# A change to a kernel

A Trainium2 kernel in raw Bass. Each change is traced through the code before it is run; then its result is given, and at the end why.

## The inputs

From the reference program:

~~~python
kernel_name = 'mk_conv_preact_d2_conv_nchw512_r2_ba38c7'
~~~

The reference program's inputs, by name, type and shape:

~~~text
x: float32 [4, 256, 32, 32]
L0_conv_ln_w: float32 [256]
L0_conv_ln_b: float32 [256]
L0_conv_q_w: float32 [256, 256]
L0_conv_k_w: float32 [256, 256]
L0_conv_v_w: float32 [256, 256]
L0_conv_o_w: float32 [256, 256]
L0_conv_W1: float32 [8, 32, 32]
L0_conv_b1: float32 [8, 1, 32]
L0_conv_ttt_ln_w: float32 [8, 32]
L0_conv_ttt_ln_b: float32 [8, 32]
L0_conv_lr_w: float32 [8, 1, 256]
L0_conv_lr_b: float32 [8, 1, 1]
L0_conv_tok_idx_delta: float32 [16]
L0_conv_post_w: float32 [256]
L0_conv_post_b: float32 [256]
L1_conv_W: float32 [256, 281]
L1_conv_bias: float32 [256]
~~~

## The kernel

This version passes the check below. Parts that the changes do not touch are left out, as marked.

~~~python
from contextlib import ExitStack
import numpy as np
import concourse.bass as bass
from concourse import mybir
F32 = mybir.dt.float32
ALU = mybir.AluOpType
ACT = mybir.ActivationFunctionType
AX = mybir.AxisListType
ds = bass.ds
P = 128
B, C, H, W_ = 4, 256, 32, 32
N = H * W_
NT = B * N
J = C // P
# ... lines 15 to 17 left out
BLK = 512
NBLK = NT // BLK
PER = N // BLK
# ... lines 21 to 28 left out
CONST = dict(ident=P, mean_c=P, mean_g=P, chunk_ones=P, emask=E, emask_k=E, causal=E * CS, inv_t=CS,
# ... lines 30 to 32 left out
def columns(widths):
    at, out = 0, {}
    for name, w in widths.items():
        out[name] = (at, w)
        at += w
    return out, at
CONST_AT, NCONST = columns(CONST)
PARAM_AT, NPARAM = columns(PARAM)
def build(nc, x, out, wq, wk, wv, wo, wlr, wx, ws, params, consts, rope):
    ctx = ExitStack()
    with ctx:
# ... lines 44 to 47 left out
        X = sb("X", [P, J, NT])
        KP = sb("KP", [P, J, NT])
        QP = sb("QP", [P, J, NT])
        TK = sb("TK", [P, J, 2, NT])
        TT, KN = TK[:, :, 0, :], TK[:, :, 1, :]
# ... lines 53 to 57 left out
        def pcol(name, i=0, n=1, rows=P):
            at = PARAM_AT[name][0] + i
            return par[0:rows, at:at + n]
# ... lines 61 to 88 left out
        class Carve:
            def __init__(self):
                self.at = 0
            def __call__(self, *dims):
                n = int(np.prod(dims))
                v = work[:, self.at:self.at + n]
                self.at += n
                assert self.at <= work.shape[1], self.at
# ... lines 97 to 101 left out
        PS = ctx.enter_context(nc.psum_tensor("PS", [P, 8, BLK], F32))
# ... lines 103 to 106 left out
        def ccol(name, i=0, n=None, rows=P):
            at, w = CONST_AT[name]
            n = w - i if n is None else n
            return cst[0:rows, at + i:at + i + n]
        ident, mean_c, mean_g = ccol("ident"), ccol("mean_c"), ccol("mean_g")
        def group_norm(block, src, tag, extra_vector=None, extra_loads=None, have_stats=False):
            s_bn, s_mv, s_g1, s_gc, s_dev, s_g2, s_var, s_sd, s_r, s_a = (
                sem(f"{tag}_{n}") for n in ("bn", "mv", "g1", "gc", "dev", "g2", "var", "sd", "r", "a"))
            s_in = [sem(f"{tag}_in{b}") for b in range(B)]
            s_par = sem(f"{tag}_par")
            st = stat.rearrange("p (b h j s) -> p b h j s", b=B, h=PER, s=6)
            @block.sync
            def _(sp):
# ... lines 120 to 122 left out
            def _(dve):
                for b in range(0 if have_stats else B):
                    for j in range(J):
                        if extra_loads:
                            dve.wait_ge(s_in[b], 16)
                        for h in range(PER):
                            nc.vector.bn_stats(
                                st[:, b, h, j, :],
                                src[:, j, b * N + h * BLK:b * N + (h + 1) * BLK]).then_inc(s_bn, 1)
                    if b == 0 and extra_vector:
                        extra_vector(dve, s_par)
                if not have_stats:
                    dve.wait_ge(s_bn, B * J * PER)
# ... lines 136 to 147 left out
                nc.vector.tensor_tensor(gdev, PS[:, 1, 0:B * J], g2[:, :, 1], ALU.add).then_inc(s_var, 1)
# ... lines 149 to 154 left out
            def _(pe):
# ... lines 156 to 162 left out
            def _(act):
# ... lines 164 to 171 left out
        sq = carve(J, BLK)
        sd = carve(P)
# ... lines 174 to 184 left out
        def first_loads(sp, s_in, s_par):
            sp.dma_start(X[:, :, 0:N], xv[:, :, 0, :]).then_inc(s_in[0], 16)
            sp.dma_start(par[:, :], params).then_inc(s_par, 16)
            sp.dma_start(cst[:, 0:FIRST], consts[:, 0:FIRST]).then_inc(s_par, 16)
            for b in range(1, B):
                sp.dma_start(X[:, :, b * N:(b + 1) * N], xv[:, :, b, :]).then_inc(s_in[b], 16)
# ... lines 191 to 198 left out
        with nc.Block() as block:
            s_d = sem("derive")
            def derive(dve, s_par):
# ... lines 202 to 212 left out
                link(nc.vector.tensor_tensor(tok, ccol("inv_t"), pcol("delta", 0, CS), ALU.add))
                link(nc.vector.tensor_scalar(tok, tok, 0.0, None, ALU.max))
                link(nc.vector.tensor_tensor(
                    amask.rearrange("p (e t) -> p e t", e=E),
                    ccol("causal").rearrange("p (e t) -> p e t", e=E),
                    tok.unsqueeze(1).broadcast_to([P, E, CS]), ALU.mult))
                link(nc.vector.tensor_scalar(amask, amask, -1.0, None, ALU.mult))
                link(nc.vector.tensor_scalar(upd_mask, ccol("emask"), tok[:, CS - 1:CS], -1.0,
                                             ALU.mult, ALU.mult))
                link(nc.vector.tensor_scalar(ones_blk[:, :], ccol("chunk_ones"), tok[:, CS - 1:CS], -1.0,
                                             ALU.mult, ALU.mult))
                w1 = pcol("w1", 0, J * HD).rearrange("p (j d) -> p j d", d=HD)
                link(nc.vector.tensor_reduce(gdev[:, 0:J], w1, AX.X, ALU.add))
                link(nc.vector.tensor_reduce(gdev[:, J:J + 1], pcol("b1_row", 0, HD), AX.X, ALU.add))
                link(nc.vector.scalar_tensor_tensor(
                    w0.rearrange("p (j d) -> p j d", d=HD),
                    gdev[:, 0:J].unsqueeze(2).broadcast_to([P, J, HD]), -1.0 / HD, w1, ALU.mult, ALU.add))
                link(nc.vector.scalar_tensor_tensor(
                    b0, gdev[:, J:J + 1].broadcast_to([P, HD]), -1.0 / HD, pcol("b1_row", 0, HD),
                    ALU.mult, ALU.add))
            @block.gpsimd
            def _(pool):
                pool.memset(eps5, EPS_GN).then_inc(s_k0, 1)
                pool.memset(eps6, EPS_IN).then_inc(s_k0, 1)
                pool.memset(one, 1.0).then_inc(s_k0, 1)
                pool.memset(wl, 0.0).then_inc(s_wl0, 1)
                pool.memset(pick[:, :, :], 0.0).then_inc(s_pick, 1)
                pool.wait_ge(s_pick, 1)
                for g in range(4):
                    pool.memset(pick[HD * g:HD * g + 1, g, :], 1.0).then_inc(s_pick, 1)
            group_norm(block, X, "gn1", derive, first_loads)
        swap = [(i + HD // 2) % HD for i in range(HD)]
        def blk_of(t, i):
# ... lines 246 to 252 stand in the diff
                return src[:, j, ds((i if at is None else at[i]) * BLK, BLK)]
            def act_a(act, i):
                for j in range(J):
                    scale(act, i, j).then_inc(q["in"], 1)
# ... lines 257 to 266 stand in the diff
                pool.wait_ge(q["sq"], there)
                if not first:
                    pool.wait_ge(q["var"], var)
                nc.gpsimd.tensor_tensor(sums[1], sq[:, 0, :], sq[:, 1, :], ALU.add).then_inc(q["addsq"], 1)
# ... lines 271 to 279 stand in the diff
                for j in range(J):
                    m = nc.tensor.matmul(PS[:, 0, :], mean_c, tile(i, j), start=(j == 0), stop=(j == J - 1))
                m.then_inc(q["mean"], 1)
            def dve_center(dve, i):
                dve.wait_ge(q["mean"], i + 1)
                for j in range(J):
                    nc.vector.tensor_tensor(tile(i, j), tile(i, j), PS[:, 0, :], ALU.subtract
                                            ).then_inc(q["xc"], 1)
            def act_square(act, i, first):
                if not first:
                    act.wait_ge(q["addsq" if sums else "var"], i + 0)
                for j in range(J):
                    act.wait_ge(s_k0, 2)
                    act.wait_ge(q["xc"], i * J + j + 1)
                    nc.scalar.activation(sq[:, j, :], tile(i, j), ACT.Square).then_inc(q["sq"], 1)
            def pe_var(pe, i, first):
                if not first:
                    pe.wait_ge(q["xh"], i * J)
                if sums:
                    pe.wait_ge(q["addsq"], i + 1)
                else:
                    pe.wait_ge(q["sq"], i * J + J)
                parts = (sums[1],) if sums else (sq[:, 0, :], sq[:, 1, :])
                for k, v in enumerate(parts):
                    for g in range(4):
                        m = nc.tensor.matmul(PS[HD * g:HD * g + HD, 1, 0:P], mean_c[:, 0:HD],
                                             v[:, g * P:(g + 1) * P], start=(k == 0),
                                             stop=(k == len(parts) - 1), skip_group_check=True)
                m.then_inc(q["var"], 1)
            def act_sd(act, i, first):
                act.wait_ge(q["var"], i + 1)
                if not first:
                    act.wait_ge(q["wide"], i + 0)
                nc.scalar.activation(sd, PS[:, 1, 0:P], ACT.Sqrt, bias=eps).then_inc(q["sd"], 1)
            def dve_invert(dve, i):
                dve.wait_ge(q["sd"], i + 1)
                nc.vector.reciprocal(sd, sd).then_inc(q["rs"], 1)
            def pe_widen(pe, i, first):
# ... lines 318 to 322 left out
                for g in range(4):
                    if spread_bank == 1:
                        m = nc.tensor.matmul(PS[:, 1, g * P:(g + 1) * P], pick[:, g, :], sd,
                                             start=True, stop=True, skip_group_check=True)
                    else:
                        rows = slice(HD * g, HD * g + HD)
                        m = nc.tensor.matmul(PS[:, spread_bank + g, 0:P], pick[rows, g, :], sd[rows, :],
                                             start=True, stop=True, skip_group_check=True)
                m.then_inc(q["wide"], 1)
            def dve_scale(dve, i):
                dve.wait_ge(q["wide"], i + 1)
                for j in range(J):
                    if spread_bank == 1:
                        nc.vector.tensor_tensor(tile(i, j), tile(i, j), PS[:, 1, :], ALU.mult
                                                ).then_inc(q["xh"], 1)
                    else:
                        quarters = tile(i, j).rearrange("p (g n) -> p g n", g=4)
                        nc.vector.tensor_tensor(quarters, quarters, PS[:, spread_bank:spread_bank + 4, 0:P],
                                                ALU.mult).then_inc(q["xh"], 1)
            def act_affine(act, i):
                for j in range(J):
                    act.wait_ge(s_k0, 2)
                    act.wait_ge(q["xh"], i * J + j + 1)
                    nc.scalar.activation(tile(i, j), tile(i, j), ACT.Identity, scale=pcol(w, j),
                                         bias=pcol(b, j)).then_inc(q["xn"], 1)
            return q, tile, act_a, pe_mean, dve_center, act_square, pe_var, act_sd, dve_invert, pe_widen, dve_scale, \
                act_affine, pool_sum, pool_sum_squares
        ga8 = sb("ga8", [P, 2, J, NBLK])
        def spread_gn(dve, s):
            for k, src in enumerate((gn_a, gn_c)):
                for j in range(J):
                    nc.vector.tensor_copy(
                        ga8[:, k, j, :].rearrange("p (b h) -> p b h", h=PER),
                        src.rearrange("p (b j) -> p b j", j=J)[:, :, j].unsqueeze(2).broadcast_to([P, B, PER])
                    ).then_inc(s, 1)
        s_sp, s_qperm = sem("gn_spread"), sem("qperm")
        with nc.Block() as block:
            q1, xt, act_a, pe_mean, dve_center, act_square, pe_var, act_sd, dve_invert, pe_widen, dve_scale, \
                act_affine, pool_sum, pool_sum_squares = \
                layer_norm("ln1", X, sq, sd, eps5, "ln_w", "ln_b",
                           lambda act, i, j: nc.scalar.activation(
                               X[:, j, ds(i * BLK, BLK)], X[:, j, ds(i * BLK, BLK)], ACT.Identity,
                               scale=ga8[:, 0, j, ds(i, 1)], bias=ga8[:, 1, j, ds(i, 1)]),
                           1, sums=(sum_x, sum_sq))
# ... lines 367 to 370 left out
            def rate_rows(i):
                if isinstance(i, int) and i == 0:
                    return lrt[:, 0:P]
                return X[:, 0, ds((i - 1) * BLK, P)]
            @block.sync
            def _(sp):
                def permute(i, first):
# ... lines 378 to 380 left out
                    for k in range(J):
                        for a2 in range(2):
                            for e in range(E):
                                a = 2 * k + a2
                                r = 2 * HD * a2 + HD * e
                                sp.dma_start(KN[HD * a:HD * a + HD, e, ds(i * BLK, BLK)],
                                             KP[r:r + HD, k, ds(i * BLK, BLK)]).then_inc(s_kperm, 16)
                permute(0, True)
                with sp.Fori(1, NBLK) as i:
                    permute(i, False)
                sp.wait_ge(s_kperm, NBLK * 128)
                sp.wait_ge(s_sp2, 16)
            @block.tensor
            def _(pe):
# ... lines 395 to 436 left out
                for i in range(1, NBLK):
                    body(i, False)
                pe.wait_ge(s_lr, NBLK)
                pe.wait_ge(q1["xh"], NBLK * J)
                for i in range(NBLK):
# ... lines 442 to 445 left out
                pe.wait_ge(q1["xc"], NBLK * J)
# ... lines 447 to 456 left out
            def _(dve):
                def rope_in(i, m, first):
# ... lines 459 to 462 left out
                    h = ds((i % PER) * BLK, BLK)
                    nc.vector.tensor_tensor(kc[:, t, :], PS[:, 2 + m, :], cosT[:, h], ALU.mult).then_inc(s_kc, 1)
                    nc.vector.stream_shuffle(ksw[:, t, :], PS[:, 2 + m, :], swap).then_inc(s_ksw, 1)
                def finish_target(i):
                    dve.wait_ge(s_kperm, i * 128 + 128)
                    for j in range(J):
                        dve.wait_ge(s_tt, i * J + j + 1)
                        nc.vector.scalar_tensor_tensor(TT[:, j, ds(i * BLK, BLK)], KN[:, j, ds(i * BLK, BLK)],
                                                       pcol("g", j), TT[:, j, ds(i * BLK, BLK)],
                                                       ALU.mult, ALU.add).then_inc(s_ttf, 1)
                def body(i, first):
# ... lines 474 to 477 left out
                    for m in range(2 * J):
                        rope_in(i, m, first)
                        if m == J - 1 and has(i, 1):
                            dve_scale(dve, i + 1)
# ... lines 482 to 492 left out
                dve_scale(dve, 0)
                body(0, True)
                with dve.Fori(1, NBLK - 2) as i:
                    body(i, False)
                body(NBLK - 2, False)
                body(NBLK - 1, False)
# ... lines 499 to 502 left out
                finish_target(NBLK - 1)
            @block.gpsimd
            def _(pool):
                def rope_out(i, m):
                    t = m % 2
                    dst = (KP if m < J else QP)[:, m % J, ds(i * BLK, BLK)]
                    h = ds((i % PER) * BLK, BLK)
# ... lines 510 to 515 left out
                    nc.gpsimd.tensor_tensor(dst, ksw[:, t, :], kc[:, t, :], ALU.add).then_inc(s_rope, 1)
# ... lines 517 to 529 left out
                with pool.Fori(0, NBLK - 3) as i:
                    body(i)
                for i in range(NBLK - 3, NBLK):
                    body(i)
            @block.scalar
            def _(act):
                def v_out(i, j):
                    act.wait_ge(s_proj, i * NPJ + 2 * J + j + 2)
                    nc.scalar.activation(TT[:, j, ds(i * BLK, BLK)], PS[:, 2 + 2 * J + j, :], ACT.Identity,
                                         scale=neg_g[:, j:j + 1], bias=bbg[:, j:j + 1]).then_inc(s_tt, 1)
# ... lines 540 to 543 left out
                def body(i):
# ... lines 545 to 550 left out
                    if has(i, 1):
                        act_affine(act, i + 1)
# ... lines 553 to 562 left out
                act_affine(act, 0)
                body(0)
                with act.Fori(1, NBLK - 3) as i:
                    body(i)
                for i in range(NBLK - 3, NBLK):
# ... lines 568 to 573 left out
                    ).then_inc(s_sig, 1)
        carve = Carve()
        KT2 = [carve(J * B, E, CS) for _ in range(2)]
        QT2 = [carve(J * B, E, CS) for _ in range(2)]
        R = [carve(J, B, HD + 2 * CS) for _ in range(2)]
        TKH = [carve(2, B, HD) for _ in range(2)]
        KHX = [carve(B, E, HD) for _ in range(2)]
        S1 = [carve(B * 2, CS) for _ in range(2)]
        AM = [carve(B, 2, E, CS) for _ in range(2)]
        Bs = [carve(B, HD) for _ in range(2)]
        Z1, ZC, PZ, TS, SQ, YL, YC, WX = (carve(B, HD) for _ in range(8))
        YY = carve(2, B, HD)
        GL = [carve(B, HD) for _ in range(2)]
        ZQ = [carve(B, HD) for _ in range(2)]
        SQQ, ZN, ZT = (carve(B, HD) for _ in range(3))
        ss, sz, ssq, sd1 = (carve(B) for _ in range(4))
        vq = [carve(2 * B) for _ in range(2)]
        var1, sdq = [v[:, 0:B] for v in vq], [v[:, B:2 * B] for v in vq]
        lead = carve(2, B)
        sums, cc = carve(2 * B), carve(2, B)
        def bc(v, n=HD):
            return v.unsqueeze(2).broadcast_to([P, v.shape[1], n])
        WB, BB, ZB, QB = 0, 2, (3, 4), (5, 6)
        ZW = HD + 2 * CS
        sq, sd = carve(J, BLK), carve(P)
        spare = KP[:, :, :].rearrange("p j n -> p (j n)")[:, 3 * J * (H + 2 * PAD) * W_:]
        wxt = spare[:, 0:J * C].rearrange("p (j c) -> p j c", j=J)
        wsw = spare[:, J * C:J * C + C]
        s_w2 = sem("w2")
        s_pre, s_wo, s_o, s_oc, s_x1, s_st2 = (sem(n) for n in ("pre", "wo", "o", "oc", "x1", "stats2"))
        ORDER = [i * PER + h for h in range(PER) for i in range(B)]
        s_xr = [sem(f"xr{b}") for b in range(B)]
        def gain(act, i, j):
# ... lines 607 to 615 stand in the diff
            q = {n: sem(f"scan_{n}") for n in names}
            def chunk(t, c):
                return t.rearrange("p j (b n) -> p (j b) n", b=B)[:, :, ds(c * CS, CS)]
            def past(c, n):
                return c >= n if isinstance(c, int) else n <= 4
            def run_chunks(eng, body):
                for c in range(4):
                    body(c, c % 2)
                with eng.Fori(2, NC // 2 - 2) as pair:
                    c = pair * 2
                    body(c, 0)
                    body(c + 1, 1)
                for c in range(NC - 4, NC):
                    body(c, c % 2)
            GAIN_AT, PRE_AT = NC // 2 + 8, NC - 8
            is_last = lambda c: isinstance(c, int) and c == NC - 1
            near_end = lambda c: isinstance(c, int) and c >= NC - 2
            @block.tensor
            def _(pe):
                for k in range(J):
                    nc.tensor.matmul(PS[:, WB + k, 0:B * HD].rearrange("p (b d) -> p b d", b=B), ident,
                                     w0[:, k * HD:(k + 1) * HD].unsqueeze(1).broadcast_to([P, B, HD]),
                                     start=True, stop=True, skip_group_check=True)
                nc.tensor.matmul(PS[:, BB, 0:B * HD].rearrange("p (b d) -> p b d", b=B), ident,
                                 b0.unsqueeze(1).broadcast_to([P, B, HD]), start=True, stop=True,
                                 skip_group_check=True).then_inc(q["init"], 1)
                def base(n, p, ready, state):
                    pe.wait_ge(q["init"], 1)
                    pe.wait_ge(q["kt2"], ready)
                    pe.wait_ge(q["qr"], ready)
                    pe.wait_ge(q["kr"], min(n + 1, NC - 1) if isinstance(n, int) else ready)
                    pe.wait_ge(q["wcopy"], state)
                    for b in range(B):
# ... lines 649 to 693 left out
                        update(o)
                        grads(HD, QB[o], o, 0).then_inc(q["attn"], 1)
                    else:
                        base(0, 0, 1, 1)
                    if not is_last(c):
                        base(c + 1, o, nxt, now)
                    pe.wait_ge(q["init"], 1)
                    pe.wait_ge(q["qt2"], now)
                    pe.wait_ge(q["wcopy"], now)
                    if past(c, 2):
                        pe.wait_ge(q["zq"], before)
                    for b in range(B):
                        for k in range(J):
                            for a2 in range(2):
                                r, a = 2 * HD * a2, 2 * k + a2
                                mm = nc.tensor.matmul(
                                    PS[HD * a:HD * a + HD, QB[p], b * HD:b * HD + HD],
                                    QT2[p][r:r + 64, k * B + b, :, :].rearrange("p e t -> p (e t)"),
                                    R[o][r:r + 64, k, b, 0:HD], start=(b == 0), stop=False,
                                    skip_group_check=True)
                    mm.then_inc(q["qbase"], 1)
                run_chunks(pe, body)
                pe_mean(pe, 0, True)
                pe.wait_ge(q["gl"], NC)
                pe.wait_ge(q["am"], NC)
                grads(HD, QB[1], 1, 0).then_inc(q["attn"], 1)
                def project(i, first):
                    if has(i, 2):
                        pe_mean(pe, i + 2, False)
                    if has(i, 1):
                        pe_var(pe, i + 1, False)
                    pe.wait_ge(q2["xn"], i * J + J)
                    for m in range(J):
# ... lines 727 to 733 stand in the diff
                        mm.then_inc(s_o, 1)
                pe.wait_ge(s_wo, 16)
                pe.wait_ge(q["bcopy"], NC)
                pe_mean(pe, 1, False)
                pe_var(pe, 0, True)
                pe_widen(pe, 0, True)
                for i in range(NBLK):
                    project(i, i == 0)
            @block.vector
            def _(dve):
                def rows_of(c, p):
                    if past(c, 2):
                        dve.wait_ge(q["khx"], c - 1)
                    nc.vector.transpose(
                        TKH[p].rearrange("p s b d -> p (s b d)"),
                        TK[:, :, :, :].rearrange("p e s (b n) -> p (s b) e n", b=B)[:, :, :, ds(c * CS, CS)]
                    ).then_inc(q["tkh"], 1)
                def out_rows(c, p):
                    dve.wait_ge(q["attn"], c + 1)
                    if past(c, 2):
                        dve.wait_ge(q["zn"], c - 1)
                    nc.vector.tensor_tensor(ZQ[p], PS[:, QB[p], 0:B * HD].rearrange("p (b d) -> p b d", b=B),
                                            Bs[p], ALU.add).then_inc(q["zq"], 1)
                def out_var(c):
                    dve.wait_ge(q["sqq"], c + 1)
                    nc.vector.tensor_reduce(ssq, SQQ, AX.X, ALU.add).then_inc(q["ssq"], 1)
                def out_r(c):
                    dve.wait_ge(q["sdq"], c + 1)
                    o = 1 - c % 2
                    nc.vector.reciprocal(sdq[o], sdq[o]).then_inc(q["rq"], 1)
                def out_turn(c):
                    dve.wait_ge(q["zn"], c + 1)
                    nc.vector.transpose(ZT.rearrange("p b d -> p (b d)"), ZN.rearrange("p b d -> p (b d)")
                                        ).then_inc(q["zt"], 1)
                def body(c, p):
# ... lines 769 to 774 left out
                    nc.vector.tensor_tensor(Z1, zb, Bs[1 - p] if past(c, 1) else Bs[0], ALU.add
# ... lines 776 to 779 left out
                    nc.vector.tensor_reduce(sz, Z1, AX.X, ALU.add).then_inc(q["sz"], 1)
                    dve.wait_ge(q["sq"], c + 1)
                    nc.vector.tensor_reduce(ss, SQ, AX.X, ALU.add).then_inc(q["ss"], 1)
                    dve.wait_ge(q["sz"], c + 1)
                    nc.vector.scalar_tensor_tensor(ZC, bc(sz), -1.0 / HD, Z1, ALU.mult, ALU.add
# ... lines 785 to 789 left out
                    dve.wait_ge(q["sd"], c + 1)
# ... lines 791 to 800 left out
                    nc.vector.tensor_tensor(YY[:, 0, :, :], PZ, TS, ALU.add).then_inc(q["y"], 1)
# ... lines 802 to 805 left out
                    nc.vector.tensor_reduce(sums, YY.rearrange("p s b d -> p (s b) d"), AX.X, ALU.add
                                            ).then_inc(q["m"], 1)
                    dve.wait_ge(q["m"], c + 1)
                    dve.wait_ge(q["u2"], c + 1)
                    nc.vector.scalar_tensor_tensor(
                        cc.rearrange("p s b -> p (s b)"), sums, -1.0 / HD,
                        lead.rearrange("p s b -> p (s b)"), ALU.mult, ALU.mult).then_inc(q["c"], 1)
                    dve.wait_ge(q["c"], c + 1)
                    nc.vector.tensor_tensor(WX, ZC, bc(cc[:, 1, :]), ALU.mult).then_inc(q["w"], 1)
                    dve.wait_ge(q["yl"], c + 1)
                    nc.vector.tensor_tensor(YC, YL, bc(cc[:, 0, :]), ALU.add).then_inc(q["yc"], 1)
                    dve.wait_ge(q["w"], c + 1)
                    dve.wait_ge(q["yc"], c + 1)
                    nc.vector.tensor_tensor(GL[p], WX, YC, ALU.add).then_inc(q["gl"], 1)
                    if not is_last(c):
                        rows_of(c + 1, 1 - p)
                    if past(c, 1):
                        out_rows(c - 1, 1 - p)
                rows_of(0, 0)
                for c in range(NC):
                    body(c, c % 2)
                dve_center(dve, 0)
                dve.wait_ge(q["ot"], NC - 4)
                out_turn(NC - 4)
                out_r(NC - 3)
                out_rows(NC - 1, 1)
                out_var(NC - 2)
                out_r(NC - 2)
                dve.wait_ge(q["ot"], NC - 3)
                out_turn(NC - 3)
                out_var(NC - 1)
                out_r(NC - 1)
                dve_invert(dve, 0)
                dve_center(dve, 1)
                dve.wait_ge(q["ot"], NC - 2)
                out_turn(NC - 2)
# ... lines 842 to 848 stand in the diff
                            stat.rearrange("p (k s) -> p k s", s=6)[:, ORDER[i] * J + m, :],
                            blk_of(KN[:, m, :], ORDER[i])).then_inc(s_st2, 1)
                dve_center(dve, 2)
                dve_invert(dve, 1)
                dve_scale(dve, 1)
                for i in range(1, NBLK - 2):
                    dve_center(dve, i + 2)
                    dve_invert(dve, i + 1)
                    statistics(i - 1)
                    dve_scale(dve, i + 1)
                dve_invert(dve, NBLK - 1)
                dve_scale(dve, NBLK - 1)
                for i in range(NBLK - 3, NBLK):
                    statistics(i)
            @block.gpsimd
            def _(pool):
                def blocks(c, p):
                    if past(c, 2):
                        pool.wait_ge(q["base"], c - 1)
                    nc.gpsimd.tensor_tensor(
                        KT2[p], chunk(KP, c).unsqueeze(2).broadcast_to([P, J * B, E, CS]),
                        ccol("emask_k").unsqueeze(1).unsqueeze(3).broadcast_to([P, J * B, E, CS]),
                        ALU.mult).then_inc(q["kt2"], 1)
                def queries(c, p):
                    if past(c, 2):
                        pool.wait_ge(q["base"], c - 1)
                    nc.gpsimd.tensor_copy(R[p].rearrange("p k b n -> p (k b) n")[:, :, HD:HD + CS],
                                          chunk(QP, c)).then_inc(q["qr"], 1)
                def masks(c, p):
                    pool.wait_ge(q["s1"], c + 1)
                    if past(c, 2):
                        pool.wait_ge(q["attn"], c - 1)
                    nc.gpsimd.tensor_tensor(
                        AM[p].rearrange("p b s e t -> p (b s) e t"),
                        S1[p].unsqueeze(2).broadcast_to([P, 2 * B, E, CS]),
                        mask2.rearrange("p (k e t) -> p k e t", e=E, t=CS), ALU.mult).then_inc(q["am"], 1)
                def out_norm(c, p):
                    if past(c, 1):
                        pool.wait_ge(q["zt"], c + 0)
                    nc.gpsimd.tensor_tensor(ZN, ZQ[p], bc(sdq[1 - p]), ALU.mult).then_inc(q["zn"], 1)
                def body(c, p):
                    if past(c, 1) and not is_last(c):
                        pool.wait_ge(q["p"], c + 1)
                        blocks(c + 1, 1 - p)
                    pool.wait_ge(q["r"], c + 1)
                    nc.gpsimd.tensor_tensor(lead[:, 0, :], var1[p], lrh[:, ds(c, 1), :].squeeze(1), ALU.mult
                                            ).then_inc(q["u"], 1)
                    pool.wait_ge(q["u"], c + 1)
                    nc.gpsimd.tensor_tensor(lead[:, 1, :], var1[p], lead[:, 0, :], ALU.mult).then_inc(q["u2"], 1)
                    pool.wait_ge(q["y"], c + 1)
# ... lines 899 to 904 stand in the diff
                    if not is_last(c):
                        masks(c + 1, 1 - p)
                    if not near_end(c):
                        queries(c + 2, p)
                for c in range(2):
                    blocks(c, c)
                    queries(c, c)
                masks(0, 0)
                def pre(i):
                    for j in range(J):
                        pool.wait_ge(q2["in"], i * J + j + 1)
# ... lines 916 to 927 stand in the diff
                    pool.wait_ge(q["rq"], c - NC + 4)
# ... lines 929 to 941 stand in the diff
                def state_w(p):
                    for k in range(J):
                        w = nc.scalar.activation(R[p][:, k, :, 0:HD], wb[:, k, :, :], ACT.Copy)
                    return w
                def state_b(p):
                    nc.scalar.activation(Bs[p], PS[:, BB, 0:B * HD].rearrange("p (b d) -> p b d", b=B),
                                         ACT.Copy).then_inc(q["bcopy"], 1)
                def khx(c, p):
                    act.wait_ge(q["tkh"], c + 1)
                    for e in range(E):
                        kx = nc.scalar.activation(KHX[p][:, :, e, :], TKH[p][:, 1, :, :], ACT.Copy,
                                                  scale=upd_mask[:, e:e + 1])
                    kx.then_inc(q["khx"], 1)
                def next_k(c, p):
                    if past(c, 2):
                        act.wait_ge(q["base"], c - 1)
                    nc.scalar.activation(R[p].rearrange("p k b n -> p (k b) n")[:, :, HD + CS:ZW],
                                         chunk(KP, c + 1), ACT.Copy).then_inc(q["kr"], 1)
                def qt2(c, p):
                    if past(c, 2):
                        act.wait_ge(q["qbase"], c - 1)
                    for e in range(E):
                        a = nc.scalar.activation(QT2[p][:, :, e, :], chunk(QP, c), ACT.Copy,
                                                 scale=ccol("emask_k", e, 1))
                    a.then_inc(q["qt2"], 1)
                def products(c, p):
                    act.wait_ge(q["base"], c + 1)
                    nc.scalar.activation(
                        S1[p].rearrange("p (b s) t -> p b (s t)", b=B),
                        PS[:, ZB[p], 0:B * ZW].rearrange("p (b n) -> p b n", b=B)[:, :, HD:ZW],
                        ACT.Identity, bias=one).then_inc(q["s1"], 1)
                def out_square(c, p):
                    act.wait_ge(q["zq"], c + 1)
                    nc.scalar.activation(SQQ, ZQ[p], ACT.Square).then_inc(q["sqq"], 1)
                def out_sd(c, p):
# ... lines 977 to 979 left out
                    nc.scalar.activation(sdq[1 - p], ssq, ACT.Sqrt, bias=eps6, scale=1.0 / HD).then_inc(q["sdq"], 1)
                def out_store(c):
                    act.wait_ge(q["zt"], c + 1)
                    nc.scalar.activation(
                        TT.rearrange("p e (b n) -> p e b n", b=B)[:, :, :, ds(c * CS, CS)],
                        ZT.rearrange("p b (e t) -> p e b t", e=E), ACT.Copy).then_inc(q["ot"], 1)
                def body(c, p):
                    act.wait_ge(q["z"], c + 1)
                    nc.scalar.activation(SQ, Z1, ACT.Square).then_inc(q["sq"], 1)
                    act.wait_ge(q["ss"], c + 1)
                    nc.scalar.activation(sd1, ss, ACT.Sqrt, bias=eps6, scale=1.0 / HD).then_inc(q["sd"], 1)
                    if past(c, 1):
                        act.wait_ge(q["u2"], c + 0)
                    nc.scalar.activation(var1[p], ss, ACT.Identity, bias=eps6, scale=1.0 / HD).then_inc(q["v"], 1)
                    if past(c, 1):
                        act.wait_ge(q["upd"], c + 0)
                        state_w(1 - p).then_inc(q["wcopy"], 1)
                        state_b(p)
                    if GAIN_AT <= c < GAIN_AT + B * J:
                        i, j = divmod(c - GAIN_AT, J)
                        act.wait_ge(q["ot"], NC // PER)
                        gain(act, i, j).then_inc(q2["in"], 1)
                    khx(c, p)
                    if not is_last(c):
                        products(c + 1, 1 - p)
                        qt2(c + 1, 1 - p)
                    if not isinstance(c, int) or c + 3 < NC:
                        next_k(c + 2, p)
                    if past(c, 2):
                        out_sd(c - 2, p)
                    if past(c, 1):
                        out_square(c - 1, 1 - p)
                    if past(c, 4):
                        out_store(c - 4)
                next_k(0, 0)
                next_k(1, 1)
                act.wait_ge(q["init"], 1)
                state_w(0)
                state_w(1).then_inc(q["wcopy"], 1)
                state_b(0)
                products(0, 0)
# ... lines 1021 to 1034 stand in the diff
                        act_square(act, i + 2, False)
                    if has(i, 4):
                        act_a(act, i + 4)
                    if has(i, 1):
                        act_affine(act, i + 1)
                act_square(act, 0, True)
                out_store(NC - 4)
                out_sd(NC - 2, 0)
                out_square(NC - 1, 1)
                out_store(NC - 3)
                out_sd(NC - 1, 1)
                act_sd(act, 0, True)
                out_store(NC - 2)
                act_square(act, 1, False)
                act_affine(act, 0)
                out_store(NC - 1)
# ... lines 1051 to 1057 stand in the diff
                    for a2 in range(2):
                        for e in range(E):
                            a = 2 * k + a2
                            r = 2 * HD * a2 + HD * e
                            sp.dma_start(X[HD * a:HD * a + HD, e, :], QP[r:r + HD, k, :]).then_inc(s_qperm, 16)
                sp.dma_start(wsm[:, :, :], wo).then_inc(s_wo, 16)
                sp.wait_ge(s_qperm, 16 * 2 * J * E)
                sp.wait_ge(q["tkh"], NC)
                for b in range(B):
                    sp.dma_start(KN[:, :, b * N:(b + 1) * N], xv[:, :, b, :]).then_inc(s_xr[b], 16)
                sp.wait_ge(q["qbase"], NC)
                sp.dma_start(wxt, wx).then_inc(s_w2, 16)
                for g in range(4):
                    sp.dma_start(wsw[HD * g:HD * g + S, :], ws).then_inc(s_w2, 16)
        with nc.Block() as block:
            group_norm(block, KN, "gn2", have_stats=True)
        flat = lambda t: t[:, :, :].rearrange("p j n -> p (j n)")
        NXP = J * XW * W_
        XP = [flat(KP)[:, s * NXP:(s + 1) * NXP].rearrange("p (j r x) -> p j r x", j=J, x=W_)
              for s in range(3)]
        NG = NRB * KS * XW
        GW = KS * W_
        G = flat(QP)[:, 0:NG]
        STAGES = [(NRB * KS, XW, 16, 20), (NRB * KS, 20, 8, 12), (NRB * KS, 12, 4, 8),
                  (NRB * KS, 8, 2, 6), (NRB * KS, 6, 1, KS)]
        FIRST_BIT = 2
        carve = Carve()
        DST, SRC = [], [G.rearrange("p (r w) -> p r w", w=XW)]
        at = [flat(QP), NG]
        for k, (r, w, _, kept) in enumerate(STAGES):
            n = r * kept
            if at[1] + n > J * NT:
                at = [TT[:, 0, :], 0]
            DST.append(at[0][:, at[1]:at[1] + n].rearrange("p (r w) -> p r w", w=kept))
            if k + 1 < len(STAGES):
                SRC.append(at[0][:, at[1]:at[1] + n].rearrange("p (r w) -> p r w", w=STAGES[k + 1][1]))
            at[1] += n
        TMP = [flat(X)[:, k * 2048:k * 2048 + r * kept].rearrange("p (r w) -> p r w", w=kept)
               for k, (r, w, _, kept) in zip((0, 1, 2, 0, 1), STAGES)]
        YB = [TT[:, 1, s * 2048:(s + 1) * 2048].rearrange("p (k n) -> p k n", k=PER * J)
# ... lines 1098 to 1101 left out
        DT = carve(PER, P)
        ov = out.rearrange("b (j p) n -> p j b n", p=P)
        with nc.Block() as block:
# ... lines 1105 to 1113 left out
            CV = PER * J
            CB = (2, 3, 6, 7)
            @block.sync
            def _(sp):
                def store(b, p, h):
                    if b == B - 1 and h == PER - 1:
# ... lines 1120 to 1122 left out
                    for o in range(J):
                        if b == B - 1 and h == PER - 1 and o:
# ... lines 1125 to 1127 left out
                for b in range(B):
                    for h in range(PER):
# ... lines 1130 to 1133 left out
            def _(pool):
# ... lines 1135 to 1141 left out
                def fin(b, p, k):
                    h, o = divmod(k, J)
                    pool.wait_ge(s_relu, b * CV + k + 1)
                    nc.gpsimd.tensor_tensor(YB[p][:, k, :], YB[p][:, k, :],
                                            KN[:, o, ds(b * N + h * BLK, BLK)], ALU.add).then_inc(s_y, 1)
# ... lines 1147 to 1150 left out
            def _(pe):
# ... lines 1152 to 1178 left out
                def turn(b):
# ... lines 1180 to 1182 left out
                    for h in range(PER):
                        nc.tensor.transpose(PS[:, 4 + h, 0:P], DN[:, 4 * h:4 * h + 4, :].rearrange(
                            "p g s -> p (g s)"), ident).then_inc(s_dt, 1)
                def described(b):
                    for step in range(CV):
                        for k in range(CV):
# ... lines 1189 to 1193 left out
                            else:
                                pe.wait_ge(s_dtc, b * PER + h + 1)
# ... lines 1196 to 1209 left out
            def _(dve):
                def body(b, first):
                    for k, (r, w, sh, kept) in enumerate(STAGES):
# ... lines 1213 to 1219 left out
                        nc.vector.scalar_tensor_tensor(DST[k], SRC[k][:, :, 0:kept], ccol("shift_off", FIRST_BIT + k, 1),
                                                       TMP[k], ALU.mult, ALU.add).then_inc(s_st, 1)
# ... lines 1222 to 1225 left out
                    nc.vector.tensor_reduce(nrm, DSQ, AX.X, ALU.add).then_inc(s_dss, 1)
# ... lines 1227 to 1236 left out
                nc.vector.tensor_scalar(XP[0][:, j, PAD:PAD + H, :].rearrange("p r x -> p (r x)"), KN[:, j, 0:N],
                                        gn_a[:, j:j + 1], gn_c[:, j:j + 1], ALU.mult, ALU.add).then_inc(s_x0, 1)
# ... lines 1239 to 1241 left out
                for o in range(J):
# ... lines 1243 to 1245 left out
                    nc.vector.tensor_scalar(YB[1][:, k, :], PS[:, CB[k], :], pcol("conv_b", o), 0.0, ALU.add, ALU.max
                                            ).then_inc(s_rlast, 1)
                for o in range(J):
                    k = CV - J + o
                    dve.wait_ge(s_rlast, o + 1)
                    nc.vector.tensor_tensor(YB[1][:, k, :], YB[1][:, k, :], KN[:, o, NT - BLK:NT], ALU.add
                                            ).then_inc(s_ylast, 1)
            @block.scalar
            def _(act):
                def scale(b, n=J):
                    if b >= 3:
                        act.wait_ge(s_conv, (b - 2) * CV)
                    for j in range(n):
                        nc.scalar.activation(
                            XP[b % 3][:, j, PAD:PAD + H, :].rearrange("p r x -> p (r x)"),
                            KN[:, j, b * N:(b + 1) * N], ACT.Identity, scale=gn_a[:, b * J + j:b * J + j + 1],
                            bias=gn_c[:, b * J + j:b * J + j + 1]).then_inc(s_xg, 1)
                def evacuate(b):
                    if b:
                        act.wait_ge(s_st, (b - 1) * NS + 1)
                    for g in range(NRB // 2):
                        act.wait_ge(s_gram, b * (NRB // 2) + g + 1)
                        nc.scalar.activation(
                            G.rearrange("p (a r x) -> p a r x", a=NRB, x=XW)[:, 2 * g:2 * g + 2, :, PAD:PAD + W_]
                            .rearrange("p a r x -> p (a r) x"),
                            PS[:, g % 2, 0:2 * GW].rearrange("p (r x) -> p r x", x=W_), ACT.Copy
# ... lines 1272 to 1275 left out
                def descriptor(b):
                    if b:
                        act.wait_ge(s_conv, b * CV)
                    for h in range(2):
                        act.wait_ge(s_dt, b * 2 + h + 1)
                        nc.scalar.activation(DT[:, h, :], PS[:, 4 + h, 0:P], ACT.Copy).then_inc(s_dtc, 1)
# ... lines 1282 to 1290 left out
                scale(0, 1)
                scale(1)
                evacuate(0)
                scale(2)
                for b in range(B):
# ... lines 1296 to 1298 left out
                    if 3 <= b + 2 < B:
                        scale(b + 2)
                    descriptor(b)
                    relu(b)
def constants():
# ... lines 1304 to 1307 left out
    c["mean_c"] = np.full((P, P), 1.0 / C)
# ... lines 1309 to 1368 left out
~~~

## The check

Each version is built for the chip and then run in the instruction-level simulator with its race detector on. The run must end, and the outputs must be finite and agree with the reference within bounds. A version can fail by a data race, a semaphore race, a deadlock, NaN or inf, wrong values, a read of memory that it has not written, or a refusal by the build. The simulator fills memory that was never written with NaN and refuses most reads of bytes that still belong to an earlier tile. The race detector takes semaphore waits and drains, with what follows from them, as order. Queue order serves between TensorE's matmuls and transposes, except in the row-tile case below; on another engine it does not order a compute instruction's write after an earlier compute instruction's read, whatever the distance. It also counts as data races, when nothing orders them, two engines on one PSUM bank and 32-partition quadrant, reads included; two matmuls from different row tiles of one tiling mode into one bank and quadrant; and two Pool instructions in which different Q7 cores both read or both write the same 16 partitions, the cores being counted from each operand's start partition. A wait on an engine's compute instruction covers its earlier compute instructions. Most reads of SBUF or PSUM bytes last written under another tensor's name are refused, padding included.

## Change 1, to the kernel above

~~~diff
--- before.py
+++ after.py
@@ -246,7 +246,7 @@
             return t[:, ds(i * BLK, BLK)]
         def has(i, n):
             return not isinstance(i, int) or i + n < NBLK
-        def layer_norm(tag, src, sq, sd, eps, w, b, scale, spread_bank, ready=None, sums=None, at=None):
+        def layer_norm(tag, src, sq, sd, eps, w, b, scale, spread_bank, ready=None, sums=None, at=None, presum=None):
             q = {n: sem(f"{tag}_{n}") for n in ("in", "mean", "xc", "sq", "var", "sd", "rs", "wide", "xh", "xn", "add",
                                                "addsq")}
             def tile(i, j):
@@ -257,10 +257,10 @@
             def pool_sum(pool, i, first):
                 mean, there = value(pool, i + 0), value(pool, i * J + J)
                 pool.wait_ge(s_k0, 2)
-                pool.wait_ge(q["in"], there)
+                pool.wait_ge(ready or q["in"], there)
                 if not first:
                     pool.wait_ge(q["mean"], mean)
-                nc.gpsimd.tensor_tensor(sums[0], tile(i, 0), tile(i, 1), ALU.add).then_inc(q["add"], 1)
+                nc.gpsimd.tensor_tensor(sums[0] if sums else presum(i), tile(i, 0), tile(i, 1), ALU.add).then_inc(q["add"], 1)
             def pool_sum_squares(pool, i, first):
                 var, there = value(pool, i + 0), value(pool, i * J + J)
                 pool.wait_ge(s_k0, 2)
@@ -271,9 +271,9 @@
             def pe_mean(pe, i, first):
                 if not first:
                     pe.wait_ge(q["xc"], i * J)
-                if sums:
+                if sums or presum:
                     pe.wait_ge(q["add"], i + 1)
-                    nc.tensor.matmul(PS[:, 0, :], mean_c, sums[0], start=True, stop=True
+                    nc.tensor.matmul(PS[:, 0, :], mean_c, sums[0] if sums else presum(i), start=True, stop=True
                                      ).then_inc(q["mean"], 1)
                     return
                 pe.wait_ge(ready or q["in"], i * J + J)
@@ -607,9 +607,9 @@
             return nc.scalar.activation(blk_of(TT[:, j, :], ORDER[i]), blk_of(TT[:, j, :], ORDER[i]), ACT.Identity,
                                         scale=pcol("g", j), bias=pcol("bb", j))
         q2, ot, act_a, pe_mean, dve_center, act_square, pe_var, act_sd, dve_invert, pe_widen, \
-            dve_scale, act_affine, _, _ = \
+            dve_scale, act_affine, pool_sum2, _ = \
             layer_norm("ln2", TT, sq, sd, eps6, "post_w", "post_b", gain,
-                       4, ready=s_pre, at=ORDER)
+                       4, ready=s_pre, at=ORDER, presum=lambda i: blk_of(X[:, 0, :], ORDER[i]))
         with nc.Block() as block:
             names = ("init wcopy bcopy kt2 qt2 qr kr tkh khx base qbase corr s1 am z p sq ss sz zc v sd r ts y yp m u u2 "
                      "yl c w yc gl upd attn zq sqq ssq sdq rq zn zt ot").split()
@@ -727,7 +727,7 @@
                         if m == 1 and has(i, 1):
                             pe_widen(pe, i + 1, False)
                         if not first:
-                            pe.wait_ge(s_oc, (i - 1) * J + m + 1)
+                            pe.wait_ge(s_x1, (i - 1) * J + m + 1)
                         for j in range(J):
                             mm = nc.tensor.matmul(PS[:, 2 + m, :], wsm[:, j, m * P:(m + 1) * P], ot(i, j),
                                                   start=(j == 0), stop=(j == J - 1))
@@ -842,7 +842,14 @@
                 dve_scale(dve, 0)
                 dve.wait_ge(q["ot"], NC - 1)
                 out_turn(NC - 1)
+                def residual(i):
+                    dve.wait_ge(s_xr[ORDER[i] // PER], 16)
+                    for m in range(J):
+                        dve.wait_ge(s_o, i * J + m + 1)
+                        nc.vector.tensor_tensor(blk_of(KN[:, m, :], ORDER[i]), blk_of(KN[:, m, :], ORDER[i]),
+                                                PS[:, 2 + m, :], ALU.add).then_inc(s_x1, 1)
                 def statistics(i):
+                    residual(i)
                     for m in range(J):
                         dve.wait_ge(s_x1, i * J + m + 1)
                         nc.vector.bn_stats(
@@ -899,6 +906,7 @@
                     nc.gpsimd.tensor_tensor(YL, YY[:, 0, :, :], bc(lead[:, 0, :]), ALU.mult).then_inc(q["yl"], 1)
                     if c == PRE_AT:
                         pre(0)
+                        pool_sum2(pool, 0, True)
                     pool.wait_ge(q["gl"], c + 1)
                     if past(c, 3):
                         out_norm(c - 3, 1 - p)
@@ -916,12 +924,6 @@
                         pool.wait_ge(s_qperm, 16 * 2 * J * E)
                         nc.gpsimd.tensor_tensor(blk_of(TT[:, j, :], ORDER[i]), blk_of(TT[:, j, :], ORDER[i]),
                                                 blk_of(X[:, j, :], ORDER[i]), ALU.add).then_inc(s_pre, 1)
-                def residual(i):
-                    pool.wait_ge(s_xr[ORDER[i] // PER], 16)
-                    for m in range(J):
-                        pool.wait_ge(s_oc, i * J + m + 1)
-                        nc.gpsimd.tensor_tensor(blk_of(KN[:, m, :], ORDER[i]), blk_of(X[:, m, :], ORDER[i]),
-                                                blk_of(KN[:, m, :], ORDER[i]), ALU.add).then_inc(s_x1, 1)
                 for c in range(NC):
                     body(c, c % 2)
                 for c in (NC - 3, NC - 2, NC - 1):
@@ -929,13 +931,14 @@
                     out_norm(c, c % 2)
                     if c == NC - 3:
                         pre(1)
+                        pool_sum2(pool, 1, False)
                 pre(2)
+                pool_sum2(pool, 2, False)
                 pre(3)
-                for i in range(NBLK - 4):
-                    pre(i + 4)
-                    residual(i)
-                for i in range(NBLK - 4, NBLK):
-                    residual(i)
+                for i in range(3, NBLK):
+                    pool_sum2(pool, i, False)
+                    if i + 1 < NBLK:
+                        pre(i + 1)
             @block.scalar
             def _(act):
                 wb = PS[:, WB:WB + J, 0:B * HD].rearrange("p k (b d) -> p k b d", b=B)
@@ -1021,14 +1024,7 @@
                 qt2(0, 0)
                 for c in range(NC):
                     body(c, c % 2)
-                def output(i):
-                    for m in range(J):
-                        act.wait_ge(s_o, i * J + m + 1)
-                        nc.scalar.activation(blk_of(X[:, m, :], ORDER[i]), PS[:, 2 + m, :], ACT.Copy
-                                             ).then_inc(s_oc, 1)
                 def follow(i):
-                    if i > 0:
-                        output(i - 1)
                     if has(i, 1):
                         act_sd(act, i + 1, False)
                     if has(i, 2):
@@ -1051,7 +1047,6 @@
                 act.wait_ge(q["ot"], NC)
                 for i in range(NBLK):
                     follow(i)
-                output(NBLK - 1)
             @block.sync
             def _(sp):
                 for k in range(J):
~~~

### Trace

1. Hunks in order.
 - `layer_norm` gains the parameter `presum`.
 - `pool_sum` waits `ready or q["in"]` and writes `sums[0] if sums else presum(i)`.
 - `pe_mean` takes the summed operand when `presum` is given, after `q["add"]`, into bank 0.
 - The ln2 call binds `pool_sum2` and passes `presum` as X[:, 0, block ORDER[i]].
 - `project` waits on `s_x1` in place of `s_oc` before writing banks 2 and 3.
 - Vector gets `residual(i)`, called at the head of `statistics(i)`: KN += PS[:, 2+m, :], raising `s_x1`.
 - Pool gets `pool_sum2(pool, 0, True)` at `PRE_AT`, loses its `residual`, gets `pool_sum2` for blocks 1 and 2, and has a new closing loop.
 - Scalar loses `output`, with its `s_o` waits and `s_oc` increments.

2. `pool_sum` for ln1. There `ready` is None and `sums` is given, so the wait is still `q["in"]` and the target still `sums[0]`. ln1 is unaltered.

3. Does `pool_sum2(i)` overwrite X bytes still wanted? `pre(i)` reads X[:, j, block] on Pool and raises `s_pre`. `pool_sum2(i)` waits `s_pre` >= 2i+2, so both reads are complete. The permuting DMAs into X are covered by `pre`'s wait on `s_qperm`. Every i has its own block, so no later sum reuses the bytes. X is written under its own name throughout. The operands are SBUF, which is what Pool needs.

4. Does the centring overwrite TT while Pool is summing it? `dve_center(i)` waits `q["mean"]` >= i+1; that matmul waits `q["add"]` >= i+1, which Pool raises after the sum. The chain orders them. `pe_mean(i)` also waits `q["xc"]` >= 2i, so bank 0 has been read for block i-1 before it is rewritten.

5. Pool's waits at the tail. `pool_sum2(1)` needs mean >= 1. `pe_mean(0)` follows `run_chunks` on TensorE and needs add >= 1, raised at `PRE_AT`. `pool_sum2(1)` stands before `out_norm(NC-2)`; `pe_mean(1)` needs add >= 2 and xc >= 2, both reachable. `pool_sum2(2)` needs mean 2, from `pe_mean(1)`. For i = 3 to 7, mean >= i comes from `pe_mean(i-1)` in `project(i-3)`. No cycle arises through Pool up to this point.

6. Is the Vector residual legal and ordered? It has one PSUM input, one SBUF input and an SBUF output in fp32; the Trainium skill's PSUM page allows a VectorE instruction one tensor input from PSUM. `s_xr[ORDER[i] // PER]` >= 16 covers the DMA into KN, `s_o` >= 2i+m+1 covers the matmul, and `bn_stats` waits `s_x1` >= 2i+m+1 before reading KN. The bank is handed back by the new `s_x1` wait in `project`. As memory accesses these are ordered.

7. The new wait makes TensorE depend on Vector's place in its queue, so the loops need running. NBLK = 4·1024/512 = 8 and J = 2. TensorE runs, for each i: `pe_mean(i+2)`, `pe_var(i+1)`, the xn wait, then m=0 {wait `s_x1` >= 2(i-1)+1, matmuls}, m=1 {`pe_widen(i+1)`, wait, matmuls}. Vector runs scale(0), center(2), invert(1), scale(1); then for i = 1 to 5 center(i+2), invert(i+1), statistics(i-1), scale(i+1); then invert(7), scale(7), statistics(5), (6), (7).

8. First trips. `project(0)` has no `s_x1` wait; it leaves `s_o` = 2 and, after widen(1), wide = 2. `project(1)` issues mean(3) and var(2), then at m=0 wants `s_x1` >= 1. Vector at i=1 does center(3) with mean 4, invert(2) via `act_sd(2)` with var 3, then residual(0) with `s_o` already 2. `s_x1` becomes 2, widen(2) is issued at m=1, and scale(2) gets wide 3. This trip closes.

9. Late steady trip. `project(5)` issues mean(7) and var(6); at m=0 it wants `s_x1` >= 9. Vector at i=5 does center(7), invert(6), residual(4) with `s_o` >= 10 from `project(4)`, so `s_x1` = 10. widen(6) lets scale(6) run with wide 7. Vector's loop ends here: residuals 0 to 4 are done and `s_x1` is 10.

10. `project(6)`: `has(6, 2)` is false, so there is no mean. `pe_var(7)` needs xh >= 14, given by scale(6). affine(6) gives xn 14. At m=0 the line `pe.wait_ge(s_x1, (i - 1) * J + m + 1)` asks for 5·2+0+1 = 11, that is, residual(5) for m=0.

11. Where is residual(5) issued? Only in `for i in range(NBLK - 3, NBLK): statistics(i)`, after `dve_invert(dve, NBLK - 1)` and `dve_scale(dve, NBLK - 1)`. invert(7) passes, since var(7) was issued. scale(7) does `dve.wait_ge(q["wide"], i + 1)`, which is 8.

12. Can wide reach 8 earlier? The increments are one from `pe_widen(pe, 0, True)` and one from each `project(0)` to `project(6)` at `if m == 1 and has(i, 1)`. The eighth is widen(7), in `project(6)` at m=1, behind the m=0 wait for `s_x1` >= 11 on TensorE's queue. Vector waits for wide 8 with `s_x1` at 10, and TensorE waits for `s_x1` 11 with wide at 7. Neither count has another source: Pool's `residual` is removed and `s_x1` is raised only on Vector.

13. Did the removed code avoid this? The old wait was `s_oc` >= 11, raised by Scalar's `output(5)` in `follow(6)`, which needed only `s_o`. That independent drain of banks 2 and 3 is gone. Scalar's remaining waits cannot release either side.

14. Weighing. The memory order of the new accesses holds, and no earlier fault appears in the printed lines. The cycle between TensorE and Vector at `project(6)` depends only on program order and counts, so it occurs on every schedule. The forecast is a deadlock.

Verdict before the run: it deadlocks (chance of passing: 3 in 100).

### Result

The version deadlocked.

~~~text
DeadlockException: Deadlock detected!
simulate(): machine quiescent with 16 timeline(s) still parked — deadlock:
  Core 0: DVE waits for PE, PE waits for DVE.
  The program has branches, so an instruction said to be still to come may never run.
  Core 0: DVE is stuck at I-5498 (TensorTensor, kernel.py:340): ln2_wide (Sem167) is 7 and must be >= 8. PE I-2623 (Matmult, kernel.py:329) would add 1, but comes 6 instructions after I-2616, where PE is stuck.
  Core 0: PE is stuck at I-2616 (Matmult, kernel.py:732): x1 (Sem154) is 10 and must be >= 11. DVE I-5502 (TensorTensor, kernel.py:849) would add 1, but comes 3 instructions after I-5498, where DVE is stuck; 5 more instructions would add to it.
  Core 0: PL is stuck at I-8601 (EventSemaphore, just after kernel.py:263): barrier_Pool_Activation_PE_DVE_SP_gather (Sem96) is 1 and must be >= 4. ACT I-8592 (Drain, just before kernel.py:168) would add 1, but comes 4 instructions after I-8560, where ACT is stuck; 10 more instructions would ad
~~~

## Trying a fix

Steps 10 to 12 found this: `ln2_wide` 7 of 8 is Vector in `dve_scale(dve, NBLK - 1)`, and `x1` 10 of 11 is TensorE in `project(6)`. The repair must issue `residual(5)` before that scale; moving `statistics(NBLK - 3)` up continues the loop's order.

~~~diff
--- before.py
+++ after.py
@@ -865,6 +865,7 @@
                     dve_scale(dve, i + 1)
                 dve_invert(dve, NBLK - 1)
+                statistics(NBLK - 3)
                 dve_scale(dve, NBLK - 1)
-                for i in range(NBLK - 3, NBLK):
+                for i in range(NBLK - 2, NBLK):
                     statistics(i)
             @block.gpsimd
~~~

`statistics(5)` needs `s_o` 11 and 12, which `project(5)` raises once `s_x1` is 10. It brings `s_x1` to 12, so `project(6)` issues widen(7), scale(7) gets wide 8, and affine(7) gives xn 16 to `project(7)`. Its last wait, `s_x1` 14, is met by `statistics(6)`. Each block still gets its statistics once. The remaining risk is a race in the new Pool sums or Vector residual that the deadlock hid; steps 3, 4 and 6 hold, so it weighs little. Chance of passing: 90 in 100.

The patched version passed the check.

The run confirms that the patch cures the cycle; it was not run on a chip. It adds no wait and drops none: one call moves up in Vector's queue. No hunk of change 1 was tested alone. The try's "must" is too strict. By the printed lines, issuing widen(7) on TensorE ahead of the m=0 wait for `s_x1` in `project(6)` would also break the cycle, and `statistics(NBLK - 3)` could stand before `dve_invert(dve, NBLK - 1)` as well. Neither was run, and lines 318 to 322 of `pe_widen` are left out.

## Why change 1 failed

The deciding rule comes from the code: each engine's stream stops at an unmet wait, and here each missing increment lies behind the other engine's wait. Before the change Scalar's `output` emptied banks 2 and 3 and needed only `s_o`. A chip would hang too (not run): the Trainium skill's page "Debugging Trainium Hangs" lists unsatisfiable semaphore waits as a cause.

The trace in hindsight. The forecast was right, and by the true cause; steps 10 to 12 decided it and hold. Step 13 rightly names the lost independent drain. The verdict rests on no left-out line. The patched version's pass settles, under this check, the doubts over the new sums in X, the centring order and Vector's PSUM read; the chip's behaviour on them was not run.

To carry over. When emptying a buffer, such as a PSUM bank, moves to an engine that also waits on the producing engine for other work, step through both instruction streams over the last trips: the loop's tail may place the emptying behind a wait that only the blocked producer can satisfy.
